# A change to a kernel

A Trainium2 kernel in Tile for eight cores. Each change is traced through the code before it is run; then its result is given, and at the end why.

## The inputs

From the reference program:

~~~python
kernel_name = 'mk_adaln_d1_jaxref_r8_7ec6e3'
~~~

The reference program's inputs, by name, type and shape, before any split over the cores:

~~~text
L0_attn_hidden_states: bfloat16 [4, 1024, 256]
L0_attn_W_qkv: bfloat16 [256, 8192]
L0_attn_W_z: bfloat16 [256, 4096]
L0_attn_W_b: bfloat16 [256, 32]
L0_attn_W_a: bfloat16 [256, 32]
L0_attn_conv_w: bfloat16 [8192, 4]
L0_attn_conv_b: bfloat16 [8192]
L0_attn_dt_bias: bfloat16 [32]
L0_attn_A_log: bfloat16 [32]
L0_attn_norm_gamma: bfloat16 [128]
L0_attn_W_out: bfloat16 [4096, 256]
L0_ffn_w_gate_up: bfloat16 [2048, 256]
L0_ffn_w_down: bfloat16 [256, 1024]
L0_c: bfloat16 [4, 256]
L0_wmod: bfloat16 [256, 1536]
~~~

## The kernel

This version passes the check below. Parts that the changes do not touch are left out, as marked.

~~~python
import concourse.bass as bass
from concourse import mybir
from concourse.kernels.custom_comms import collective
BF = mybir.dt.bfloat16
F32 = mybir.dt.float32
A = mybir.AluOpType
F = mybir.ActivationFunctionType
BIG = 30000.0
NH = 16
NC = 8
def input_shard_spec():
    b = ("core_a", "core_b")
    return {
        "L0_attn_hidden_states": (b, None, None),
        "L0_c": (b, None),
        "L0_attn_W_z": (None, "hbm"),
        "L0_attn_W_b": (None, "hbm"),
        "L0_attn_W_a": (None, "hbm"),
        "L0_attn_W_out": ("hbm", None),
        "L0_attn_dt_bias": ("hbm",),
        "L0_attn_A_log": ("hbm",),
    }
def kernel(tc, ins, outs):
    nc = tc.nc
    V, S, G, T, D = nc.vector, nc.scalar, nc.gpsimd, nc.tensor, nc.sync
    half = nc.sync.partition_id() % 2
    x_d, c_d = ins["L0_attn_hidden_states"], ins["L0_c"]
    wqkv, cw, cb = ins["L0_attn_W_qkv"], ins["L0_attn_conv_w"], ins["L0_attn_conv_b"]
    part_d = nc.dram_tensor("part_d", [1024, 256], BF)
    red_d = nc.dram_tensor("red_d", [512, 256], BF)
    fin_d = nc.dram_tensor("fin_d", [512, 256], BF)
    all_d = nc.dram_tensor("all_d", [4096, 256], BF)
    import contextlib
    with contextlib.ExitStack() as es:
        pool = lambda name, bufs=1, **k: es.enter_context(tc.tile_pool(name=name, bufs=bufs, **k))
        cp = pool("const")
        dr = pool("dr", 1, space=bass.MemoryType.DRAM)
        drp = pool("drp", 2, space=bass.MemoryType.DRAM)
        ps = pool("ps", 2, space=bass.MemoryType.PSUM)
        PSN = {"x": 3, "b": 2, "y": 2}
        def psum(tag, dt=F32, cols=512):
            return ps.tile([128, cols], dt, name=tag, tag=tag, bufs=PSN[tag])
        nwp = pool("nw")
        I32 = mybir.dt.int32
        def rsqrt(out, x, n):
            t = nwp.tile([128, 32], I32, name="nw_t", bufs=2)
            u = nwp.tile([128, 32], F32, name="nw_u", bufs=2)
            V.tensor_scalar(t[:, 0:n], x.bitcast(I32), 1, None, A.logical_shift_right)
            V.tensor_scalar(t[:, 0:n], t[:, 0:n], -1.0, 1597463007.0, A.mult, A.add)
            y = t[:, 0:n].bitcast(F32)
            for it in range(3):
                V.tensor_tensor(u[:, 0:n], y, y, A.mult)
                V.scalar_tensor_tensor(u[:, 0:n], u[:, 0:n], -0.5, x, A.mult, A.mult)
                V.scalar_tensor_tensor(out if it == 2 else y, u[:, 0:n], 1.5, y, A.add, A.mult)
        def weave(*items):
            live = [[g, float(n), 0, bg] for g, n, bg in [(i + (False,))[:3] for i in items]]
            while any(not l[3] for l in live):
                l = min(live, key=lambda l: (l[2] + 1) / l[1])
                try:
                    next(l[0])
                    l[2] += 1
                except StopIteration:
                    live.remove(l)
        def chain(*gens):
            for g in gens:
                yield from g
        ident = cp.tile([128, 128], BF, name="ident")
        ident_f = cp.tile([128, 128], F32, name="ident_f")
        upper = cp.tile([128, 128], BF, name="upper")
        ones_b = cp.tile([128, 128], BF, name="ones_b")
        cbv = cp.tile([128, 128], BF, name="cbv")
        onehot = lambda c: ident[:, c:c + 1].to_broadcast([128, 128])
        TT = [cp.tile([128, NH, 128], BF, name=f"TT{i}") for i in range(2)]
        WS = [cp.tile([128, NH, 128], BF, name=f"W{i}") for i in range(2)]
        mask16 = cp.tile([128, 4, 16], BF, name="mask16")
        Y0 = [cp.tile([128, 8, 4, 32], BF, name=f"Y0_{i}") for i in range(2)]
        Yd = [cp.tile([128, 576], BF, name=f"Yd_{i}") for i in range(2)]
        Y2d = cp.tile([128, 576], BF, name="Y2d")
        rnP = cp.tile([128, 128], F32, name="rnP")
        rstP = cp.tile([128, 128], F32, name="rstP")
        ssb = ps.tile([128, 512], F32, name="ssb", tag="ss", bufs=1)
        e_d = [dr.tile([128, NH, 128], BF, name=f"e_d{n}") for n in range(NC)]
        cT = cp.tile([128, 2], BF, name="cT")
        wqk = cp.tile([128, 2, 2048], BF, name="wqk")
        wv = cp.tile([128, 2, 2048], BF, name="wv")
        wz = cp.tile([128, 2, 2048], BF, name="wz")
        wout = cp.tile([128, NH, 256], BF, name="wout")
        cwf = cp.tile([128, 32, 4], F32, name="cwf")
        cbqf = cp.tile([128, 16], F32, name="cbqf")
        hT = cp.tile([128, 2, 1027], BF, name="hT")
        modc = cp.tile([128, 4, 2], F32, name="modc")
        gbB = cp.tile([128, 256], BF, name="gbB")
        tails = cp.tile([128, 32, 3], BF, name="tails")
        diag = cp.tile([128, 64, 128], BF, name="diag")
        diagv = cp.tile([128, 64, 128], BF, name="diagv")
        gamC = cp.tile([128, 128], F32, name="gamC")
        dj = cp.tile([128, 128], BF, name="dj")
        rows_d = dr.tile([128, 4, 2, 128], BF, name="rows_d")
        expg_d = dr.tile([128, 128], BF, name="expg_d")
        es2 = contextlib.ExitStack()
        stg = es2.enter_context(tc.tile_pool(name="stg", bufs=2))
        QK, VT, AT, PT, KT, RQ, D2, OG = {}, {}, {}, {}, {}, {}, {}, {}
        def proj_raw(w, t, t0, s):
            dst = stg.tile([128, 2, 259], BF, name="raw", bufs=4)
            pr = psum("y")
            for j in range(2):
                for k in range(2):
                    T.matmul(pr[:, 256 * j:256 * j + 256], lhsT=w[:, k, (t + j) * 128:(t + j) * 128 + 128],
                             rhs=hT[:, k, 3 + s * 256:3 + s * 256 + 256], start=(k == 0), stop=(k == 1))
            tl = tails[:, t0 + t:t0 + t + 2, :]
            G.tensor_copy(dst[:, :, 0:3], tl)
            S.copy(dst[:, :, 3:259], pr[:].rearrange("p (a b) -> p a b", a=2))
            if s < 3:
                G.tensor_copy(tl, dst[:, :, 256:259])
            return dst
        def proj_qk(s):
            qk = stg.tile([128, 16, 256], BF, name="qk", bufs=3)
            QK[s] = qk
            raws = {}
            def conv(t):
                pc = psum("y")
                for j in range(2):
                    for i in range(4):
                        T.matmul(pc[:, 256 * j:256 * j + 256], lhsT=diag[:, 4 * (t + j) + i, :], rhs=raws[t][:, j, 3 - i:259 - i], start=(i == 0), stop=(i == 3))
                for j in range(2):
                    S.activation(qk[:, t + j, :], pc[:, 256 * j:256 * j + 256], F.Silu, bias=cbqf[:, t + j:t + j + 1])
            def norm(t):
                sq = stg.tile([128, 2, 256], BF, name="sqk", bufs=1)
                V.tensor_tensor(sq[:], qk[:, t:t + 2, :], qk[:, t:t + 2, :], A.mult)
                for j in range(2):
                    for cc in range(2):
                        c0 = 64 + cc * 16 + t + j
                        T.matmul(ssb[:, c0:c0 + 1], lhsT=sq[:, j, cc * 128:cc * 128 + 128], rhs=ones_b[:, 0:1], start=True, stop=True)
            for t in range(0, 20, 2):
                if t < 16:
                    raws[t] = proj_raw(wqk, t, 0, s)
                    yield
                if s == 0 and t < 16:
                    for i in range(8):
                        V.tensor_scalar(diag[:, 4 * t + i, :], ident[:], cwf[:, t + i // 4, i % 4:i % 4 + 1], None, A.mult)
                if 2 <= t <= 16:
                    conv(t - 2)
                    yield
                if t >= 4:
                    norm(t - 4)
            yield
            rn0 = stg.tile([128, 2, 16], F32, name="rn0", bufs=1)
            rn1 = stg.tile([128, 2, 16], F32, name="rn1", bufs=1)
            rq = stg.tile([128, 2, 2, 8], F32, name="rq", bufs=3)
            RQ[s] = rq
            pn = ssb[:, 64:96].rearrange("p (a b) -> p a b", a=2)
            V.tensor_scalar(rn0[:, :, 0:8], pn[:, :, 0:8], 128.0, 128e-6, A.mult, A.add)
            V.tensor_scalar(rn0[:, :, 8:16], pn[:, :, 8:16], 1e-6, None, A.add)
            rsqrt(rn1[:].rearrange("p a b -> p (a b)"), rn0[:].rearrange("p a b -> p (a b)"), 32)
            V.tensor_copy(rq[:, 0, :, :], rn1[:, :, 0:8])
            V.tensor_tensor(rq[:, 1, :, :], rn1[:, :, 0:8], rn1[:, :, 0:8], A.mult)
            V.tensor_copy(rnP[:, 0:16].rearrange("p (a b) -> p a b", a=2), rn1[:, :, 8:16])
            yield
            prt = ssb[:, 128:256]
            T.transpose(prt, rnP[:], ident_f[:])
            rT = stg.tile([128, 128], BF, name="rT", bufs=1)
            V.tensor_copy(rT[:], prt)
            yield
            for cc in range(2):
                for t in range(0, 8, 4):
                    pb = psum("y")
                    for j in range(4):
                        T.matmul(pb[:, j * 128:j * 128 + 128], lhsT=onehot(cc * 8 + t + j), rhs=rT[:], start=True, stop=True)
                    kk = qk[:, 8 + t:12 + t, cc * 128:cc * 128 + 128]
                    V.tensor_tensor(kk, kk, pb[:].rearrange("p (a b) -> p a b", a=4), A.mult)
                    yield
        with tc.tile_pool(name="setup", bufs=1) as sp:
            cbq = sp.tile([128, 16], BF, name="cbq")
            ones_f = sp.tile([128, 128], F32, name="ones_f")
            upper_f = sp.tile([128, 128], F32, name="upper_f")
            mask_t = sp.tile([128, 64], F32, name="mask_t")
            mask_u = sp.tile([128, 64], F32, name="mask_u")
            mask_big = sp.tile([128, 128], BF, name="mask_big")
            wab = sp.tile([128, 2, 32], BF, name="wab")
            cwq = sp.tile([128, 32, 4], BF, name="cwq")
            gam = sp.tile([128, 1], BF, name="gam")
            gamf = sp.tile([128, 1], F32, name="gamf")
            dtb = sp.tile([128, NH], BF, name="dtb")
            alb = sp.tile([128, NH], BF, name="alb")
            wmod = sp.tile([128, 2, 1536], BF, name="wmod")
            xt = sp.tile([128, 8, 256], BF, name="xt")
            D.dma_start(out=cT[:], in_=c_d[0:1, :].rearrange("o (k p) -> p (o k)", p=128))
            S.dma_start(out=xt[:], in_=x_d[0, :, :].rearrange("(t p) d -> p t d", p=128))
            D.dma_start(out=wmod[:], in_=ins["L0_wmod"][:, :].rearrange("(k p) n -> p k n", p=128))
            for j in range(2):
                D.dma_start(out=wqk[:, :, 1024 * j:1024 * j + 1024],
                            in_=wqkv[:, bass.ds(half * 1024 + 2048 * j, 1024)].rearrange("(k p) n -> p k n", p=128))
                D.dma_start(out=cwq[:, 8 * j:8 * j + 8, :],
                            in_=cw[bass.ds(half * 1024 + 2048 * j, 1024), :].rearrange("(t p) k -> p t k", p=128))
                D.dma_start(out=cbq[:, 8 * j:8 * j + 8],
                            in_=cb[bass.ds(half * 1024 + 2048 * j, 1024)].rearrange("(t p) -> p t", p=128))
            S.dma_start(out=wab[:, :, 0:16], in_=ins["L0_attn_W_a"][:, :].rearrange("(k p) n -> p k n", p=128))
            S.dma_start(out=wab[:, :, 16:32], in_=ins["L0_attn_W_b"][:, :].rearrange("(k p) n -> p k n", p=128))
            S.dma_start(out=dtb[:], in_=ins["L0_attn_dt_bias"][:].unsqueeze(0).to_broadcast([128, NH]))
            S.dma_start(out=alb[:], in_=ins["L0_attn_A_log"][:].unsqueeze(0).to_broadcast([128, NH]))
            S.dma_start(out=gam[:], in_=ins["L0_attn_norm_gamma"][:].unsqueeze(1))
            D.dma_start(out=cwq[:, 16:32, :], in_=cw[bass.ds(half * 2048 + 4096, 2048), :].rearrange("(t p) k -> p t k", p=128))
            D.dma_start(out=wv[:], in_=wqkv[:, bass.ds(half * 2048 + 4096, 2048)].rearrange("(k p) n -> p k n", p=128))
            D.dma_start(out=wout[:], in_=ins["L0_attn_W_out"][:, :].rearrange("(h p) n -> p h n", p=128))
            D.dma_start(out=wz[:], in_=ins["L0_attn_W_z"][:, :].rearrange("(k p) n -> p k n", p=128))
            G.memset(ones_f[:], 1.0)
            G.affine_select(out=ident_f[:], in_=ones_f[:], pattern=[[-1, 128]], compare_op=A.is_equal, fill=0.0, base=0, channel_multiplier=1)
# ... lines 208 to 211 left out
            for t in (tails, rnP, rstP, *Y0, *Yd, Y2d):
                G.memset(t[:], 0.0)
            V.tensor_copy(ident[:], ident_f[:])
            V.tensor_copy(upper[:], upper_f[:])
            V.memset(ones_b[:], 1.0)
            V.memset(hT[:, :, 0:3], 0.0)
            V.memset(cbv[:], 0.0)
            D.dma_start(out=cbv[0:16, :], in_=cb[bass.ds(half * 2048 + 4096, 2048)].rearrange("(h c) -> h c", c=128))
            V.tensor_scalar(mask_big[:], upper[:], BIG, -BIG, A.mult, A.add)
            for el, er in (TT, WS):
                V.tensor_copy(el[:], ident[:].unsqueeze(1).to_broadcast([128, NH, 128]))
                V.tensor_copy(er[:], mask_big[:].unsqueeze(1).to_broadcast([128, NH, 128]))
            sc = sp.tile([128, 2], BF, name="sc")
            S.activation(sc[:], cT[:], F.Silu)
            scb = sp.tile([128, 2, 128], BF, name="scb")
            V.tensor_copy(scb[:], sc[:].unsqueeze(2).to_broadcast([128, 2, 128]))
            st = sp.tile([128, 8, 6], F32, name="st")
            mv = sp.tile([128, 8, 2], F32, name="mv")
            rs = sp.tile([128, 8], F32, name="rs")
            rs0 = sp.tile([128, 8], F32, name="rs0")
            for t in range(8):
                V.bn_stats(st[:, t, :], xt[:, t, :])
                V.bn_aggr(mv[:, t, :], st[:, t, :])
            V.tensor_scalar(rs0[:], mv[:, :, 1], 1e-5, None, A.add)
            rsqrt(rs[:], rs0[:], 8)
            pm = psum("x")
            for m, blk in enumerate((0, 1, 3, 4)):
                for k2 in range(2):
                    col = m * 2 + k2
                    for k in range(2):
                        T.matmul(pm[:, col:col + 1], lhsT=wmod[:, k, blk * 256 + k2 * 128: blk * 256 + k2 * 128 + 128], rhs=sc[:, k:k + 1],
                                 start=(k == 0), stop=(k == 1))
            V.tensor_copy(modc[:].rearrange("p a b -> p (a b)"), pm[:, 0:8])
            V.tensor_scalar(modc[:, 1, :], modc[:, 1, :], 1.0, None, A.add)
            V.tensor_scalar(modc[:, 3, :], modc[:, 3, :], 1.0, None, A.add)
            xn = sp.tile([128, 8, 256], BF, name="xn")
# ... lines 248 to 259 left out
            def gates():
# ... lines 261 to 265 left out
                ab = sp.tile([128, 8, 32], F32, name="ab")
# ... lines 267 to 269 left out
                eA = sp.tile([128, NH], F32, name="eA")
                yield
                S.activation(eA[:], alb[:], F.Exp)
                ax = sp.tile([128, 8, 32], F32, name="ax")
# ... lines 274 to 278 left out
                gg = sp.tile([128, 8, NH], F32, name="gg")
# ... lines 280 to 286 left out
                Gt = sp.tile([128, 128], F32, name="Gt")
                Ct = sp.tile([128, 128], F32, name="Ct")
                lb = sp.tile([128, 8, NH], F32, name="lb")
# ... lines 290 to 293 left out
                djf = sp.tile([128, 128], F32, name="djf")
# ... lines 295 to 300 left out
                rows = sp.tile([128, 4, 2, 128], BF, name="rows")
# ... lines 302 to 306 left out
                expg = sp.tile([128, 128], BF, name="expg")
# ... lines 308 to 315 left out
                g0 = sp.tile([128, 512], F32, name="g0")
                g1 = sp.tile([128, 512], F32, name="g1")
# ... lines 318 to 325 left out
                ga5 = sp.tile([128, 256], F32, name="ga5")
# ... lines 327 to 333 left out
        w1 = es2.enter_context(tc.tile_pool(name="w1", bufs=2))
        So = w1.tile([128, NH, 128], BF, name="Sst", bufs=1)
        def decay(ns):
            for n in ns:
# ... lines 338 to 340 left out
                et = stg.tile([128, NH, 128], BF, name="pP", bufs=4)
# ... lines 342 to 350 left out
        def proj_v(s):
            if s not in VT:
                VT[s] = [stg.tile([128, NH, 128], BF, name="vt", bufs=3) for _ in range(2)]
            vt = VT[s]
            rv = {}
            def conv(q, cc):
                pv = psum("y")
                for j in range(4):
                    r = rv[2 * q + j // 2]
                    T.matmul(pv[:, j * 128:j * 128 + 128], lhsT=onehot(4 * q + j), rhs=cbv[:], start=True, stop=False)
                    for i in range(4):
                        c0 = 3 + cc * 128 - i
                        T.matmul(pv[:, j * 128:j * 128 + 128], lhsT=r[:, j % 2, c0:c0 + 128], rhs=diagv[:, 16 * q + 4 * j + i, :],
                                 start=False, stop=(i == 3))
                S.activation(vt[cc][:, 4 * q:4 * q + 4, :].rearrange("p a b -> p (a b)"), pv[:], F.Silu)
            for q in range(5):
                for u in range(2):
                    if q < 4:
                        rv[2 * q + u] = proj_raw(wv, 4 * q + 2 * u, 16, s)
                        yield
                    if q > 0:
                        conv(q - 1, u)
                        yield
        def prep(s, cc):
            n = 2 * s + cc
            tk = slice(cc * 128, cc * 128 + 128)
            qk = QK[s]
            at = stg.tile([128, NH, 128], BF, name="at", bufs=2)
            pP = stg.tile([128, NH, 128], BF, name="pP", bufs=4)
            AT[n], PT[n] = at, pP
            ee = w1.tile([128, NH, 128], BF, name="ee", bufs=2)
            D.dma_start(out=ee[:], in_=e_d[n][:, :, :])
            for g in range(4):
                pk = psum("b")
                for w in range(2):
                    for j in range(2):
                        kh = 2 * g + j
                        T.matmul(pk[:, (2 * w + j) * 128:(2 * w + j) * 128 + 128], lhsT=qk[:, 8 + kh, tk], rhs=qk[:, 8 * (1 - w) + kh, tk], start=True, stop=True)
                kks = w1.tile([128, 2, 2, 128], BF, name="kks", bufs=2)
                S.copy(kks[:].rearrange("p a b c -> p (a b c)"), pk[:])
                e4 = ee[:, 4 * g:4 * g + 4, :].rearrange("p (a b) c -> p a b c", b=2)
                for w, dst in ((0, at), (1, pP)):
                    V.tensor_tensor(dst[:, 4 * g:4 * g + 4, :].rearrange("p (a b) c -> p a b c", b=2),
                                    kks[:, w, :, :].unsqueeze(2).to_broadcast([128, 2, 2, 128]), e4, A.mult)
                yield
        zt = stg.tile([128, NH, 128], BF, name="at", bufs=2)
        d2 = [[dr.tile([NH, 129, 128], BF, name=f"d2_{w}{cc}") for cc in range(2)] for w in range(2)]
# ... lines 398 to 401 left out
        def inv(s):
            d1 = [drp.tile([NH, 129, 128], BF, name=f"d1{cc}") for cc in range(2)]
            a32 = w1.tile([128, 32, 32], BF, name="a32", bufs=1)
            diag32 = [[4128, 64], [128, 32], [1, 32]]
            for cc in range(2):
                D.dma_start(out=d1[cc][:, 0:128, :].rearrange("h p c -> p h c"), in_=AT[2 * s + cc][:])
                v = d1[cc][:, :, :]
                D.dma_start(out=a32[64 * cc:64 * cc + 64, :, :], in_=bass.AP(v.tensor, v.offset, diag32))
            a16 = w1.tile([128, 2, 16, 16], BF, name="a16", bufs=1)
            t16 = w1.tile([128, 2, 16, 16], F32, name="t16", bufs=1)
            tmp = w1.tile([128, 2, 16, 16], BF, name="tmp16", bufs=1)
            G.memset(t16[:], 0.0)
            G.memset(t16[:].rearrange("p u a b -> p u (a b)")[:, :, ::17], 1.0)
            yield
            for u in range(2):
                us = slice(16 * u, 16 * u + 16)
                G.tensor_copy(a16[:, u, :, :], a32[:, us, us])
            G.memset(a32[:, 0:16, 16:32], 0.0)
            G.memset(a32[:, 16:32, 0:16], 0.0)
            yield
            for j in range(15):
                n = 15 - j
                G.tensor_tensor(tmp[:, :, :n, :j + 1], a16[:, :, j, j + 1:].unsqueeze(3).to_broadcast([128, 2, n, j + 1]),
                                t16[:, :, j:j + 1, :j + 1].to_broadcast([128, 2, n, j + 1]), A.mult)
                G.tensor_tensor(t16[:, :, j + 1:, :j + 1], t16[:, :, j + 1:, :j + 1], tmp[:, :, :n, :j + 1], A.subtract)
                yield
            for w in range(2):
                for u in range(2):
                    us = slice(16 * u, 16 * u + 16)
                    G.tensor_copy(a32[:, us, us], t16[:, u, :, :] if w == 0 else t16[:, u, :, :].rearrange("p a b -> p b a"))
                for cc in range(2):
                    v = d2[w][cc][:, :, :]
                    D.dma_start(out=bass.AP(v.tensor, v.offset, diag32), in_=a32[64 * cc:64 * cc + 64, :, :])
            yield
        def merge(s, cc):
            tt, at, W = TT[cc], AT[2 * s + cc], WS[cc]
            D.dma_start(out=W[:], in_=d2[0][cc][:, 0:128, :].rearrange("h p c -> p h c"))
            D.dma_start(out=tt[:], in_=d2[1][cc][:, 0:128, :].rearrange("h p c -> p h c"))
            yield
            MM = lambda out, lhsT, rhs: T.matmul(out, lhsT=lhsT, rhs=rhs, start=True, stop=True)
            for step in range(6):
                for g8 in range(2):
                    half_step(step, g8, tt, at, W, MM)
                    yield
        def half_step(step, g8, tt, at, W, MM):
            b = [slice(32 * r, 32 * r + 32) for r in range(4)]
            hs = slice(g8 * 8, g8 * 8 + 8)
# ... lines 449 to 493 left out
            elif step == 4:
# ... lines 495 to 498 left out
                V.tensor_copy(y2v[64:128, :, :], v4[64:128, :, :])
            else:
                p5 = psum("b")
                v5 = p5[:].rearrange("p (h c) -> p h c", h=8)
                for i, h in enumerate(hd):
                    MM(v5[:, i, :], y2[:, 64 * i:64 * i + 128], tt[:, h, 64:128])
                V.tensor_scalar(tt[0:64, hs, 64:128], v5[0:64, :, :], -1.0, None, A.mult)
        def seq(s, cc):
            n = 2 * s + cc
# ... lines 508 to 510 left out
            ktok = w1.tile([128, 8, 128], BF, name="ktok", bufs=1)
            if n < NC - 1:
                pt = psum("x", BF, 1024)
                for kh in range(8):
                    T.transpose(pt[:, kh * 128:kh * 128 + 128], qk[:, 8 + kh, tk], ident[:])
                V.tensor_copy(ktok[:].rearrange("p a b -> p (a b)"), pt[:])
            kgs, qgs, kds, rrs, uus, tzs = {}, {}, {}, {}, {}, {}
            def st0(q):
                kv = slice(2 * q, 2 * q + 2)
                if n < NC - 1:
                    kd = w1.tile([128, 4, 128], BF, name="kd", bufs=2)
                    kds[q] = kd
                    for h2 in range(2):
                        c0 = n * NH + 4 * q + h2
                        G.tensor_tensor(kd[:, h2:4:2, :], ktok[:, kv, :], dj[:, c0:c0 + 3:2].unsqueeze(2).to_broadcast([128, 2, 128]), A.mult)
                if n == 0:
                    return
                bb = w1.tile([128, 4, 128], BF, name="bb", bufs=3)
                D.dma_start(out=bb[:], in_=expg_d[n * NH + 4 * q:n * NH + 4 * q + 4, :].unsqueeze(0).to_broadcast([128, 4, 128]))
                b4 = bb[:].rearrange("p (a b) c -> p a b c", b=2)
                kg = kgs[q] = w1.tile([128, 4, 128], BF, name="kg", bufs=2)
                qg = qgs[q] = w1.tile([128, 4, 128], BF, name="qg", bufs=2)
                V.tensor_tensor(kg[:].rearrange("p (a b) c -> p a b c", b=2),
                                qk[:, 8 + 2 * q:10 + 2 * q, tk].unsqueeze(2).to_broadcast([128, 2, 2, 128]), b4, A.mult)
                V.tensor_tensor(qg[:].rearrange("p (a b) c -> p a b c", b=2),
                                qk[:, 2 * q:2 * q + 2, tk].unsqueeze(2).to_broadcast([128, 2, 2, 128]), b4, A.mult)
            def st1(q):
                if n == 0:
                    return
                p1 = psum("x")
                for j in range(4):
                    T.matmul(p1[:, j * 128:j * 128 + 128], lhsT=kgs[q][:, j, :], rhs=So[:, 4 * q + j, :], start=True, stop=True)
                rr = rrs[q] = w1.tile([128, 4, 128], BF, name="rr", bufs=2)
                V.tensor_tensor(rr[:], vt[:, 4 * q:4 * q + 4, :], p1[:].rearrange("p (a b) -> p a b", a=4), A.subtract)
            def stz(q):
                pz = psum("x")
                for j in range(4):
                    h = 4 * q + j
                    for k in range(2):
                        T.matmul(pz[:, j * 128:j * 128 + 128], lhsT=wz[:, k, h * 128:h * 128 + 128],
                                 rhs=hT[:, k, 3 + n * 128:3 + n * 128 + 128], start=(k == 0), stop=(k == 1))
                tz = tzs[q] = w1.tile([128, 4, 128], BF, name="tz", bufs=1)
                S.activation(tz[:].rearrange("p a b -> p (a b)"), pz[:], F.Tanh, scale=0.5)
            def st2(q):
                p2 = psum("x")
                for j in range(4):
                    T.matmul(p2[:, j * 128:j * 128 + 128], lhsT=tt[:, 4 * q + j, :],
                             rhs=rrs[q][:, j, :] if n > 0 else vt[:, 4 * q + j, :], start=True, stop=True)
                uu = uus[q] = w1.tile([128, 4, 128], BF, name="uu", bufs=2)
                S.copy(uu[:].rearrange("p a b -> p (a b)"), p2[:])
            def st3(q):
                hs = slice(4 * q, 4 * q + 4)
                uu = uus[q]
                p4 = psum("x")
                for j in range(4):
                    h = 4 * q + j
                    if n > 0:
                        T.matmul(p4[:, j * 128:j * 128 + 128], lhsT=So[:, h, :], rhs=qgs[q][:, j, :], start=True, stop=False)
                    T.matmul(p4[:, j * 128:j * 128 + 128], lhsT=uu[:, j, :], rhs=pP[:, h, :], start=(n == 0), stop=True)
                sq = w1.tile([128, 4, 128], BF, name="osq", bufs=1)
                S.activation(sq[:].rearrange("p a b -> p (a b)"), p4[:], F.Square)
                og = ogs[q] = w1.tile([128, 4, 128], BF, name="og", bufs=6)
                V.scalar_tensor_tensor(og[:].rearrange("p a b -> p (a b)"), tzs[q][:].rearrange("p a b -> p (a b)"), 1.0, p4[:], A.add, A.mult)
                if n < NC - 1:
                    p3 = psum("x")
                    for j in range(4):
                        T.matmul(p3[:, j * 128:j * 128 + 128], lhsT=kds[q][:, j, :], rhs=uu[:, j, :], start=True, stop=True)
                    if n > 0:
                        for j in range(4):
                            h = 4 * q + j
                            V.scalar_tensor_tensor(So[:, h, :], So[:, h, :], gamC[:, n * NH + h:n * NH + h + 1], p3[:, j * 128:j * 128 + 128], A.mult, A.add)
                    else:
                        V.tensor_copy(So[:, hs, :].rearrange("p a b -> p (a b)"), p3[:])
                return sq
            def st4(q, sq):
                for j in range(4):
                    c0 = (n % 2) * 16 + 4 * q + j
                    T.matmul(ssb[:, c0:c0 + 1], lhsT=sq[:, j, :], rhs=ones_b[:, 0:1], start=True, stop=True)
            st0(0)
            yield
            prev = None
            for q in range(4):
                if q < 3:
# ... lines 594 to 596 left out
                stz(q)
                if prev is not None:
                    st4(q - 1, prev)
                yield
                st2(q)
                yield
                prev = st3(q)
# ... lines 604 to 606 left out
        def fin(n):
            rq, og = RQ[n // 2], OG[n]
            cc = n % 2
            rst0 = w1.tile([128, 8, 2], F32, name="rst0", bufs=1)
            c0 = cc * 16
            V.tensor_tensor(rst0[:], ssb[:, c0:c0 + 16].rearrange("p (a b) -> p a b", b=2), rq[:, 1, cc, :].unsqueeze(2).to_broadcast([128, 8, 2]), A.mult)
            r2 = rst0[:].rearrange("p a b -> p (a b)")
            V.tensor_scalar(r2, r2, 1.0 / 128, 1e-6, A.mult, A.add)
            rst1 = w1.tile([128, 8, 2], F32, name="rst1", bufs=1)
            rsqrt(rst1[:].rearrange("p a b -> p (a b)"), r2, 16)
            V.tensor_tensor(rstP[:, 0:16].rearrange("p (a b) -> p a b", b=2), rst1[:], rq[:, 0, cc, :].unsqueeze(2).to_broadcast([128, 8, 2]), A.mult)
            yield
            prt = ssb[:, 128:256]
            T.transpose(prt, rstP[:], ident_f[:])
            rT = w1.tile([128, 128], BF, name="rT", bufs=1)
            V.tensor_copy(rT[:], prt)
            d3 = drp.tile([16, 128], BF, name="d3")
            D.dma_start(out=d3[:, :], in_=rT[0:16, :])
            for _ in range(4):
                yield
            for q in range(4):
                hs = slice(4 * q, 4 * q + 4)
                rb = w1.tile([128, 4, 128], BF, name="bb", bufs=3)
                D.dma_start(out=rb[:], in_=d3[4 * q:4 * q + 4, :].unsqueeze(0).to_broadcast([128, 4, 128]))
                V.tensor_tensor(og[q][:], og[q][:], rb[:], A.mult)
                yield
            po = ssb[:, 256:512]
            for h in range(NH):
                T.matmul(po, lhsT=og[h // 4][:, h % 4, :], rhs=wout[:, h, :], start=(h == 0), stop=(h == NH - 1))
            ob = w1.tile([128, 256], BF, name="ob", bufs=1)
            S.copy(ob[:], po)
            D.dma_start(out=part_d[n * 128:n * 128 + 128, :], in_=ob[:])
            yield
        HP = 1000
        def hp(g):
            while True:
                with tc.high_priority(offset=HP):
                    try:
                        next(g)
                    except StopIteration:
                        return
                yield
        MG = 13
        weave((decay((0, 1)), 8))
        weave((chain(prep(0, 0), prep(0, 1)), 1))
        weave((inv(0), 18), (decay(range(2, 8)), 24), (chain(proj_qk(1), proj_v(0)), 46))
        weave((hp(merge(0, 0)), MG), (hp(merge(0, 1)), MG))
        for s in range(4):
            if s < 3:
                C = chain(proj_qk(s + 2), proj_v(s + 1)) if s < 2 else proj_v(s + 1)
                nC = 46 if s < 2 else 20
                weave((seq(s, 0), 18), (hp(chain(prep(s + 1, 0), prep(s + 1, 1))), 8), (C, nC * 3, True))
                weave((seq(s, 1), 18), (hp(inv(s + 1)), 18), (fin(2 * s), 12), (C, nC * 3, True))
                weave((hp(merge(s + 1, 0)), MG), (hp(merge(s + 1, 1)), MG), (fin(2 * s + 1), 12), (C, nC * 0.4))
            else:
                weave((seq(s, 0), 18))
                weave((seq(s, 1), 18), (fin(2 * s), 12))
                weave((fin(7), 1))
        collective(tc, "ReduceScatter", A.add, [[0, 1], [2, 3], [4, 5], [6, 7]], [part_d[:, :]], [red_d[:, :]])
        es2.close()
        wgu = es.enter_context(tc.tile_pool(name="ffnp", bufs=1))
        x1 = wgu.tile([128, 4, 256], F32, name="x1")
        xh = wgu.tile([128, 4, 256], BF, name="xh")
        rd = wgu.tile([128, 4, 256], BF, name="rd")
        D.dma_start(out=xh[:], in_=x_d[0, bass.ds(half * 512, 512), :].rearrange("(t p) d -> p t d", p=128))
        D.dma_start(out=rd[:], in_=red_d[:, :].rearrange("(t p) d -> p t d", p=128))
        V.tensor_tensor(x1[:], xh[:], rd[:], A.add)
        h2T = wgu.tile([128, 2, 512], BF, name="h2T")
        st = wgu.tile([128, 4, 6], F32, name="st2")
        mv = wgu.tile([128, 4, 2], F32, name="mv2")
        rs = wgu.tile([128, 4], F32, name="rs2")
        rs0 = wgu.tile([128, 4], F32, name="rs02")
        for t in range(4):
            V.bn_stats(st[:, t, :], x1[:, t, :])
            V.bn_aggr(mv[:, t, :], st[:, t, :])
        V.tensor_scalar(rs0[:], mv[:, :, 1], 1e-5, None, A.add)
        rsqrt(rs[:], rs0[:], 4)
        for t in range(4):
            xn = wgu.tile([128, 256], BF, name="xn2")
            V.tensor_scalar(xn[:], x1[:, t, :], mv[:, t, 0:1], rs[:, t:t + 1], A.subtract, A.mult)
            pt = psum("x", BF, 1024)
            for k in range(2):
                T.transpose(pt[:, k * 128:k * 128 + 128], xn[:, k * 128:k * 128 + 128], ident[:])
            for k in range(2):
                V.tensor_scalar(h2T[:, k, t * 128:t * 128 + 128], pt[:, k * 128:k * 128 + 128],
                                modc[:, 3, k:k + 1], modc[:, 2, k:k + 1], A.mult, A.add)
        wdT = wgu.tile([128, 8, 256], BF, name="wdT")
        wd_n = wgu.tile([128, 2, 1024], BF, name="wd_n")
        D.dma_start(out=wd_n[:], in_=ins["L0_ffn_w_down"][:, :].rearrange("(k p) n -> p k n", p=128))
        for i in range(8):
            pt = psum("x", BF, 1024)
            for k in range(2):
                T.transpose(pt[:, k * 128:k * 128 + 128], wd_n[:, k, i * 128:i * 128 + 128], ident[:])
            V.tensor_tensor(wdT[:, i, :], pt[:, 0:256], gbB[:], A.mult)
        hh = wgu.tile([128, 8, 512], BF, name="hh")
        for i in range(8):
            wg = []
            for u in range(2):
                wn = wgu.tile([128, 256], BF, name=f"wn{u}", bufs=2)
                D.dma_start(out=wn[:], in_=ins["L0_ffn_w_gate_up"][u * 1024 + i * 128:u * 1024 + i * 128 + 128, :])
                pt = psum("x", BF, 1024)
                for k in range(2):
                    T.transpose(pt[:, k * 128:k * 128 + 128], wn[:, k * 128:k * 128 + 128], ident[:])
                wt = wgu.tile([128, 256], BF, name=f"wt{u}", bufs=2)
                V.tensor_copy(wt[:], pt[:, 0:256])
                pgu = psum("x")
                for k in range(2):
                    T.matmul(pgu[:], lhsT=wt[:, k * 128:k * 128 + 128], rhs=h2T[:, k, :], start=(k == 0), stop=(k == 1))
                wg.append(pgu)
            sg = wgu.tile([128, 512], BF, name="sg", bufs=2)
            S.activation(sg[:], wg[0][:], F.Silu)
            V.tensor_tensor(hh[:, i, :], sg[:], wg[1][:], A.mult)
        fo = wgu.tile([128, 4, 256], BF, name="fo")
        for t in range(4):
            pf = psum("y")
            for i in range(8):
                T.matmul(pf[:, 0:256], lhsT=hh[:, i, t * 128:t * 128 + 128], rhs=wdT[:, i, :], start=(i == 0), stop=(i == 7))
            V.tensor_tensor(fo[:, t, :], x1[:, t, :], pf[:, 0:256], A.add)
        D.dma_start(out=fin_d[:, :].rearrange("(t p) d -> p t d", p=128), in_=fo[:])
        collective(tc, "AllGather", A.bypass, [list(range(8))], [fin_d[:, :]], [all_d[:, :]])
        D.dma_start(out=outs[0][:, :, :].rearrange("b s d -> (b s) d"), in_=all_d[:, :])
~~~

## The check

Each version is built for the chip and then run in the instruction-level simulator with its race detector on. The run must end, and the outputs must be finite and agree with the reference within bounds. A version can fail by a data race, a semaphore race, a deadlock, NaN or inf, wrong values, a read of memory that it has not written, or a refusal by the build. The simulator fills memory that was never written with NaN and refuses most reads of bytes that still belong to an earlier tile. Tile gives a tile its slot at its first write; tiles of one tag take their slots in the order in which the code first writes them, while other ready work may be reordered; a deadlock over slots is found when the kernel is built. The race detector takes semaphore waits and drains, with what follows from them, as order. Queue order serves between TensorE's matmuls and transposes, except in the row-tile case below; on another engine it does not order a compute instruction's write after an earlier compute instruction's read, whatever the distance. It also counts as data races, when nothing orders them, two engines on one PSUM bank and 32-partition quadrant, reads included; two matmuls from different row tiles of one tiling mode into one bank and quadrant; and two Pool instructions in which different Q7 cores both read or both write the same 16 partitions, the cores being counted from each operand's start partition. A wait on an engine's compute instruction covers its earlier compute instructions. Most reads of SBUF or PSUM bytes last written under another tensor's name are refused, padding included.

## Change 1, to the kernel above

~~~diff
--- before.py
+++ after.py
@@ -1,6 +1,8 @@
 import concourse.bass as bass
 from concourse import mybir
-from concourse.kernels.custom_comms import collective
+from concourse.libnrt import PhysicalAddress
+from concourse.kernels.custom_comms.operand import DstId, remote_transfer
+from concourse.kernels.custom_comms.subchip_allgather import NODE, plan
 BF = mybir.dt.bfloat16
 F32 = mybir.dt.float32
 A = mybir.AluOpType
@@ -27,9 +29,6 @@
     x_d, c_d = ins["L0_attn_hidden_states"], ins["L0_c"]
     wqkv, cw, cb = ins["L0_attn_W_qkv"], ins["L0_attn_conv_w"], ins["L0_attn_conv_b"]
     part_d = nc.dram_tensor("part_d", [1024, 256], BF)
-    red_d = nc.dram_tensor("red_d", [512, 256], BF)
-    fin_d = nc.dram_tensor("fin_d", [512, 256], BF)
-    all_d = nc.dram_tensor("all_d", [4096, 256], BF)
     import contextlib
     with contextlib.ExitStack() as es:
         pool = lambda name, bufs=1, **k: es.enter_context(tc.tile_pool(name=name, bufs=bufs, **k))
@@ -52,6 +51,18 @@
                 V.tensor_tensor(u[:, 0:n], y, y, A.mult)
                 V.scalar_tensor_tensor(u[:, 0:n], u[:, 0:n], -0.5, x, A.mult, A.mult)
                 V.scalar_tensor_tensor(out if it == 2 else y, u[:, 0:n], 1.5, y, A.add, A.mult)
+        def weave(*items):
+            live = [[g, float(n), 0, bg] for g, n, bg in [(i + (False,))[:3] for i in items]]
+            while any(not l[3] for l in live):
+                l = min(live, key=lambda l: (l[2] + 1) / l[1])
+                try:
+                    next(l[0])
+                    l[2] += 1
+                except StopIteration:
+                    live.remove(l)
+        def chain(*gens):
+            for g in gens:
+                yield from g
         def weave(*items):
             live = [[g, float(n), 0, bg] for g, n, bg in [(i + (False,))[:3] for i in items]]
             while any(not l[3] for l in live):
@@ -97,7 +108,7 @@
         dj = cp.tile([128, 128], BF, name="dj")
         rows_d = dr.tile([128, 4, 2, 128], BF, name="rows_d")
         expg_d = dr.tile([128, 128], BF, name="expg_d")
-        es2 = contextlib.ExitStack()
+        es2 = es
         stg = es2.enter_context(tc.tile_pool(name="stg", bufs=2))
         QK, VT, AT, PT, KT, RQ, D2, OG = {}, {}, {}, {}, {}, {}, {}, {}
         def proj_raw(w, t, t0, s):
@@ -637,6 +648,105 @@
             S.copy(ob[:], po)
             D.dma_start(out=part_d[n * 128:n * 128 + 128, :], in_=ob[:])
             yield
+        view = lambda t, a, b: t[:, a:b, :].rearrange("p a b -> p (a b)")
+        wnat = view(diag, 0, 32).rearrange("p (t d) -> p t d", t=16)
+        wdn = view(diag, 32, 48).rearrange("p (k n) -> p k n", k=2)
+        wdT = view(diag, 48, 64).rearrange("p (i d) -> p i d", i=8)
+        x1 = view(diagv, 0, 16).bitcast(F32).rearrange("p (i d) -> p i d", i=4)
+        h2T = view(diagv, 16, 24).rearrange("p (k n) -> p k n", k=2)
+        xn2 = view(diagv, 24, 32).rearrange("p (i d) -> p i d", i=4)
+        xh = view(diagv, 32, 40).rearrange("p (i d) -> p i d", i=4)
+        own = view(diagv, 40, 48).rearrange("p (i d) -> p i d", i=4)
+        sgs = view(diagv, 48, 54).rearrange("p (i d) -> p i d", i=2)
+        hh = wv[:].rearrange("p a b -> p (a b)")
+        wguT = wqk
+        def ffn_weights():
+            D.dma_start(out=wnat, in_=ins["L0_ffn_w_gate_up"][:, :].rearrange("(t p) d -> p t d", p=128))
+            D.dma_start(out=wdn, in_=ins["L0_ffn_w_down"][:, :].rearrange("(k p) n -> p k n", p=128))
+            yield
+            for i in range(0, 16, 4):
+                pt = psum("y", BF, 1024)
+                for k in range(2):
+                    for j in range(4):
+                        T.transpose(pt[:, (4 * k + j) * 128:(4 * k + j) * 128 + 128], wnat[:, i + j, k * 128:k * 128 + 128], ident[:])
+                S.copy(wguT[:, :, i * 128:i * 128 + 512], pt[:].rearrange("p (k n) -> p k n", k=2))
+                yield
+            for i in range(0, 8, 4):
+                pt = psum("y", BF, 1024)
+                for j in range(4):
+                    for k in range(2):
+                        T.transpose(pt[:, (2 * j + k) * 128:(2 * j + k) * 128 + 128], wdn[:, k, (i + j) * 128:(i + j) * 128 + 128], ident[:])
+                V.tensor_tensor(wdT[:, i:i + 4, :], pt[:].rearrange("p (i d) -> p i d", i=4), gbB[:].unsqueeze(1).to_broadcast([128, 4, 256]), A.mult)
+                yield
+        chip = [list(range(8))]
+        same = plan(2, 0) == plan(2, 1)
+        def exchange(dst, src):
+            with tc.collective(replica_groups=chip, shared_outs=[dst], sems=2) as cc:
+                passed = cc.remote_sem_update_broadcast(cc.sems[1]).ins
+                for arm in tc.SwitchCoreId([mybir.EngineType.Pool], n=NODE if same else 4 * NODE):
+                    me = plan(2, arm.node_id_4 & 1)[arm.pa.phys]
+                    to = me.writes[1 - me.rank]
+                    pa = PhysicalAddress.from_phys(to.dst)
+                    cc.remote_dma_fused([remote_transfer(dst_ids=[DstId(rid=pa.rid, pnc=pa.pnc)], dma_engine_mask=to.engines,
+                                                         remote_sem=cc.sems[0].sem, src=src(me.rank), dst=dst)])
+                cc.wait_inc(cc.sems[0], 8, acquire=[dst])
+                cc.wait_inc(cc.sems[1], passed.remote_sem_inc(), acquire=[dst])
+        def ffn(i0, ni, recv):
+            N = 128 * ni
+            for i in range(i0, i0 + ni):
+                D.dma_start(out=own[:, i, :], in_=part_d[bass.ds(half * 128 + i * 256, 128), :])
+            st = w1.tile([128, 3, 6], F32, name="st2", bufs=1)
+            mv = w1.tile([128, 3, 2], F32, name="mv2", bufs=1)
+            rs = w1.tile([128, 3], F32, name="rs2", bufs=1)
+            rs0 = w1.tile([128, 3], F32, name="rs02", bufs=1)
+            for i in range(ni):
+                V.tensor_tensor(x1[:, i0 + i, :], xh[:, i0 + i, :], own[:, i0 + i, :], A.add)
+                V.tensor_tensor(x1[:, i0 + i, :], x1[:, i0 + i, :], recv[:, i, :], A.add)
+                V.bn_stats(st[:, i, :], x1[:, i0 + i, :])
+                V.bn_aggr(mv[:, i, :], st[:, i, :])
+            yield
+            V.tensor_scalar(rs0[:, 0:ni], mv[:, 0:ni, 1], 1e-5, None, A.add)
+            rsqrt(rs[:, 0:ni], rs0[:, 0:ni], ni)
+            for i in range(ni):
+                V.tensor_scalar(xn2[:, i0 + i, :], x1[:, i0 + i, :], mv[:, i, 0:1], rs[:, i:i + 1], A.subtract, A.mult)
+            yield
+            for k in range(2):
+                pt = psum("b", BF, 1024)
+                for i in range(ni):
+                    T.transpose(pt[:, i * 128:i * 128 + 128], xn2[:, i0 + i, k * 128:k * 128 + 128], ident[:])
+                V.tensor_scalar(h2T[:, k, i0 * 128:i0 * 128 + N], pt[:, 0:N], modc[:, 3, k:k + 1], modc[:, 2, k:k + 1], A.mult, A.add)
+            yield
+            hv = hh[:, i0 * 1024:i0 * 1024 + 8 * N].rearrange("p (i n) -> p i n", i=8)
+            step = 2 if ni == 1 else 1
+            for i in range(0, 8, step):
+                pgu = [psum("y"), psum("y")]
+                for u in range(2):
+                    for j in range(step):
+                        c0 = u * 1024 + (i + j) * 128
+                        for k in range(2):
+                            T.matmul(pgu[u][:, j * N:j * N + N], lhsT=wguT[:, k, c0:c0 + 128], rhs=h2T[:, k, i0 * 128:i0 * 128 + N], start=(k == 0), stop=(k == 1))
+                sg = sgs[:, (i // step) % 2, 0:step * N]
+                S.activation(sg, pgu[0][:, 0:step * N], F.Silu)
+                V.tensor_tensor(hv[:, i:i + step, :].rearrange("p a b -> p (a b)"), sg, pgu[1][:, 0:step * N], A.mult)
+                yield
+            fo = w1.tile([128, 3, 256], BF, name="fo", bufs=1)
+            FO[i0] = fo
+            for i in range(ni):
+                pf = psum("b")
+                for j in range(8):
+                    T.matmul(pf[:, 0:256], lhsT=hv[:, j, i * 128:i * 128 + 128], rhs=wdT[:, j, :], start=(j == 0), stop=(j == 7))
+                V.tensor_tensor(fo[:, i, :], x1[:, i0 + i, :], pf[:, 0:256], A.add)
+                yield
+        FO = {}
+        def gather(dst, src, i0, ni):
+            with tc.collective(replica_groups=chip, shared_outs=[dst], sems=1) as cc:
+                inc = cc.remote_dma_broadcast_einops(dst, src, remote_sem=cc.sems[0], repeat="R p f -> S p R f")
+                cc.wait_inc(cc.sems[0], inc, acquire=[dst])
+            for r in range(8):
+                o = outs[0][r // 2, :, :].rearrange("(i h p) d -> h p i d", h=2, p=128)[r % 2, :, i0:i0 + ni, :]
+                (D if r % 2 else S).dma_start(out=o, in_=dst[:, r, :].rearrange("p (i d) -> p i d", i=ni))
+        R1 = stg.tile([128, 3, 256], BF, name="R1", bufs=1)
+        R2 = stg.tile([128, 1, 256], BF, name="R2", bufs=1)
         HP = 1000
         def hp(g):
             while True:
@@ -653,75 +763,23 @@
         weave((hp(merge(0, 0)), MG), (hp(merge(0, 1)), MG))
         for s in range(4):
             if s < 3:
-                C = chain(proj_qk(s + 2), proj_v(s + 1)) if s < 2 else proj_v(s + 1)
-                nC = 46 if s < 2 else 20
+                C = chain(proj_qk(s + 2), proj_v(s + 1)) if s < 2 else chain(proj_v(s + 1), ffn_weights())
+                nC = 46 if s < 2 else 27
                 weave((seq(s, 0), 18), (hp(chain(prep(s + 1, 0), prep(s + 1, 1))), 8), (C, nC * 3, True))
                 weave((seq(s, 1), 18), (hp(inv(s + 1)), 18), (fin(2 * s), 12), (C, nC * 3, True))
                 weave((hp(merge(s + 1, 0)), MG), (hp(merge(s + 1, 1)), MG), (fin(2 * s + 1), 12), (C, nC * 0.4))
             else:
-                weave((seq(s, 0), 18))
-                weave((seq(s, 1), 18), (fin(2 * s), 12))
+                for i in range(4):
+                    D.dma_start(out=xh[:, i, :], in_=x_d[0, bass.ds(half * 128 + i * 256, 128), :])
+                pv = part_d[:, :].rearrange("(i h p) d -> h p i d", h=2, p=128)
+                exchange(R1[:], lambda rank: pv[1 - rank, :, 0:3, :])
+                f1 = ffn(0, 3, R1)
+                weave((seq(s, 0), 18), (f1, 30, True))
+                weave((seq(s, 1), 18), (fin(2 * s), 12), (f1, 18))
                 weave((fin(7), 1))
-        collective(tc, "ReduceScatter", A.add, [[0, 1], [2, 3], [4, 5], [6, 7]], [part_d[:, :]], [red_d[:, :]])
-        es2.close()
-        wgu = es.enter_context(tc.tile_pool(name="ffnp", bufs=1))
-        x1 = wgu.tile([128, 4, 256], F32, name="x1")
-        xh = wgu.tile([128, 4, 256], BF, name="xh")
-        rd = wgu.tile([128, 4, 256], BF, name="rd")
-        D.dma_start(out=xh[:], in_=x_d[0, bass.ds(half * 512, 512), :].rearrange("(t p) d -> p t d", p=128))
-        D.dma_start(out=rd[:], in_=red_d[:, :].rearrange("(t p) d -> p t d", p=128))
-        V.tensor_tensor(x1[:], xh[:], rd[:], A.add)
-        h2T = wgu.tile([128, 2, 512], BF, name="h2T")
-        st = wgu.tile([128, 4, 6], F32, name="st2")
-        mv = wgu.tile([128, 4, 2], F32, name="mv2")
-        rs = wgu.tile([128, 4], F32, name="rs2")
-        rs0 = wgu.tile([128, 4], F32, name="rs02")
-        for t in range(4):
-            V.bn_stats(st[:, t, :], x1[:, t, :])
-            V.bn_aggr(mv[:, t, :], st[:, t, :])
-        V.tensor_scalar(rs0[:], mv[:, :, 1], 1e-5, None, A.add)
-        rsqrt(rs[:], rs0[:], 4)
-        for t in range(4):
-            xn = wgu.tile([128, 256], BF, name="xn2")
-            V.tensor_scalar(xn[:], x1[:, t, :], mv[:, t, 0:1], rs[:, t:t + 1], A.subtract, A.mult)
-            pt = psum("x", BF, 1024)
-            for k in range(2):
-                T.transpose(pt[:, k * 128:k * 128 + 128], xn[:, k * 128:k * 128 + 128], ident[:])
-            for k in range(2):
-                V.tensor_scalar(h2T[:, k, t * 128:t * 128 + 128], pt[:, k * 128:k * 128 + 128],
-                                modc[:, 3, k:k + 1], modc[:, 2, k:k + 1], A.mult, A.add)
-        wdT = wgu.tile([128, 8, 256], BF, name="wdT")
-        wd_n = wgu.tile([128, 2, 1024], BF, name="wd_n")
-        D.dma_start(out=wd_n[:], in_=ins["L0_ffn_w_down"][:, :].rearrange("(k p) n -> p k n", p=128))
-        for i in range(8):
-            pt = psum("x", BF, 1024)
-            for k in range(2):
-                T.transpose(pt[:, k * 128:k * 128 + 128], wd_n[:, k, i * 128:i * 128 + 128], ident[:])
-            V.tensor_tensor(wdT[:, i, :], pt[:, 0:256], gbB[:], A.mult)
-        hh = wgu.tile([128, 8, 512], BF, name="hh")
-        for i in range(8):
-            wg = []
-            for u in range(2):
-                wn = wgu.tile([128, 256], BF, name=f"wn{u}", bufs=2)
-                D.dma_start(out=wn[:], in_=ins["L0_ffn_w_gate_up"][u * 1024 + i * 128:u * 1024 + i * 128 + 128, :])
-                pt = psum("x", BF, 1024)
-                for k in range(2):
-                    T.transpose(pt[:, k * 128:k * 128 + 128], wn[:, k * 128:k * 128 + 128], ident[:])
-                wt = wgu.tile([128, 256], BF, name=f"wt{u}", bufs=2)
-                V.tensor_copy(wt[:], pt[:, 0:256])
-                pgu = psum("x")
-                for k in range(2):
-                    T.matmul(pgu[:], lhsT=wt[:, k * 128:k * 128 + 128], rhs=h2T[:, k, :], start=(k == 0), stop=(k == 1))
-                wg.append(pgu)
-            sg = wgu.tile([128, 512], BF, name="sg", bufs=2)
-            S.activation(sg[:], wg[0][:], F.Silu)
-            V.tensor_tensor(hh[:, i, :], sg[:], wg[1][:], A.mult)
-        fo = wgu.tile([128, 4, 256], BF, name="fo")
-        for t in range(4):
-            pf = psum("y")
-            for i in range(8):
-                T.matmul(pf[:, 0:256], lhsT=hh[:, i, t * 128:t * 128 + 128], rhs=wdT[:, i, :], start=(i == 0), stop=(i == 7))
-            V.tensor_tensor(fo[:, t, :], x1[:, t, :], pf[:, 0:256], A.add)
-        D.dma_start(out=fin_d[:, :].rearrange("(t p) d -> p t d", p=128), in_=fo[:])
-        collective(tc, "AllGather", A.bypass, [list(range(8))], [fin_d[:, :]], [all_d[:, :]])
-        D.dma_start(out=outs[0][:, :, :].rearrange("b s d -> (b s) d"), in_=all_d[:, :])
+                exchange(R2[:], lambda rank: pv[1 - rank, :, 3:4, :])
+                g1 = view(diag, 0, 48).rearrange("p (r f) -> p r f", r=8)
+                gather(g1, FO[0][:].rearrange("p a b -> p (a b)"), 0, 3)
+                weave((ffn(3, 1, R2), 1))
+                g2 = wz[:, 0, :].rearrange("p (r f) -> p r f", r=8)
+                gather(g2, FO[3][:, 0, :], 3, 1)
~~~

### Trace

1. The diff, in order.
- Imports: `collective` goes; `PhysicalAddress`, `DstId`, `remote_transfer`, `NODE` and `plan` come in.
- `red_d`, `fin_d` and `all_d` go; `part_d` stays.
- `weave` and `chain`: the same text is defined a second time.
- `es2 = es`: `stg` and later `w1` stay open to the end.
- Views: `wnat`, `wdn`, `wdT` on `diag`; `x1`, `h2T`, `xn2`, `xh`, `own`, `sgs` on `diagv`; `hh` on `wv`; `wguT` is `wqk`.
- `ffn_weights`: two loads, transposes in PSUM tag "y", copies to `wguT` and `wdT`.
- `exchange`: remote DMA, two semaphores, waits of 8 and `passed.remote_sem_inc()`.
- `ffn`: new `w1` tags `st2`, `mv2`, `rs2`, `rs02`, `fo`; PSUM tags "b" and "y".
- `gather`: remote broadcast, then eight output DMAs.
- `R1`, `R2`: new `stg` tags.
- Schedule: `ffn_weights` after `proj_v(3)`; the s=3 branch runs the FFN; the old tail and pool `ffnp` go.

2. The second `weave` and `chain` equal the first, so rebinding them changes no behaviour. The three dropped DRAM tensors have no reader left, since the old tail goes with them.

3. Do the views fit their hosts? `diag` has 64 slices of 128 elements. `wnat` takes 32 slices = 4096 = 16×256; `wdn` 16 = 2048 = 2×1024; `wdT` 16 = 2048 = 8×256. In `diagv`, `x1` takes 16 slices = 2048 bf16 = 1024 fp32 = 4×256, and `h2T`, `xn2`, `xh`, `own` take 1024 each. `sgs` takes 768 = 2×384. `hh` has 4096: `ffn(0,3)` uses 0 to 3071, `ffn(3,1)` uses 3072 to 4095. None of these views overlaps another on one host.

4. Are the old contents finished with? The last `diag` and `wqk` readers are in `proj_qk(3)`, which belongs to the chain of s=1. The last `diagv` and `wv` readers are in `proj_v(3)`, which precedes `ffn_weights` in the chain of s=2. That C is a foreground item of the merge weave, so it is exhausted before s=3. Tile's access history orders these same-tensor rewrites, and the names read are the names written.

5. The weight layout. At i=0, `pt[:, (4 * k + j) * 128:...]` holds gate rows j transposed for half k, and the copy splits 1024 columns as k=2, n=512, into `wguT[:, :, 0:512]`. The last trip, i=12, fills 1536 to 2047. The down half writes `(2 * j + k) * 128`, giving d = 256 per j, multiplied by `gbB`. A BF tile of 1024 columns is 2 KiB, one bank. PSUM goes to ScalarE or VectorE with a single PSUM input, which is legal.

6. PSUM in `ffn`. `pgu = [psum("y"), psum("y")]` takes both slots of "y", written in code order, each freed by its Silu or product. In the one-block call, `step` is 2 and N = 128, so two groups share a bank at columns 0 and 128. Each group runs k=0 then k=1 before the next starts. The Trainium skill (PSUM page) says a start clears the bank's written bits and leaves data alone; the first group is already complete, so nothing is lost. Banks: x 3, b 2, y 2, ss 1, total 8, as before.

7. Rows. `half * 128 + i * 256` for i=0, half=1 is row 128; `pv[1 - rank, :, 0:3, :]` uses row i·256+h·128+p, the same split. The first exchange needs n=0..5; fin(5) ends in the merge weave of s=2. The last part, i=3, needs n=6 and 7, and `fin(7)` is exhausted before `exchange(R2[:], ...)`. The output view uses `r % 2` as h and `r // 2` as batch; the exchange's `pv[1 - rank, ...]` matches if `me.rank` agrees with `half`; `plan` is not printed.

8. Exchange semaphores. Eight is awaited on `cc.sems[0]`, and the broadcast's own count on `cc.sems[1]`; two semaphores keep the increments apart. What `to.engines` delivers per transfer is not printed, so the 8 cannot be derived here. `acquire=[dst]` ties R1's readers to both waits. No printed line shows a mix-up.

9. The one-slot `fo`. FO[0] is read by the first `gather` before FO[3] is first written, and that gather does not depend on `ffn(3,1)`, so there is no cycle. `FO[3][:, 0, :]` is the slice written. `g1` is 48 slices of `diag` = 6144 = 8×768, clear of `wdT`; `g2` is 2048 = 8×256 in `wz`, whose last reader is `stz` in seq(3,1).

10. Space. `es2.close()` and `ffnp` are gone, while `stg` and `w1`, live together, both grow. Does the w1-phase total still fit? Bytes per partition, padded to 32:
- `const`: five small tiles 1536; TT and WS 16384; mask16 128; Y0 4096; Yd and Y2d 3456; rnP and rstP 1024; cT 32; wqk, wv, wz, wout 32768; cwf 512; cbqf 64; hT 4128; modc 32; gbB 512; tails 192; diag and diagv 32768; gamC and dj 768. Sum 98400.
- `nw`: 512.
- `stg` before: raw 4224, qk 24576, sqk 1024, rn0 and rn1 256, rq 384, rT 256, vt 12288, pP 16384, at 8192. Sum 67584.
- `w1` before: Sst 4096, ee 8192, kks 2048, a32 2048, a16 1024, t16 2048, tmp16 1024, ktok 2048, kd 2048, bb 3072, kg 2048, qg 2048, rr 2048, tz 1024, uu 2048, osq 1024, og 6144, rst0 and rst1 128, rT 256, ob 512. Sum 44928.
The old total is 98400+512+67584+44928 = 211424.

11. The limit: the Trainium skill's SBUF page gives 224 KiB active less 16 KiB of descriptor scratch, about 208 KiB, that is 212992. The old kernel leaves 1568 bytes, consistent with its passing. Additions: R1 1536 and R2 512 in `stg`; st2 96, mv2 32, rs2 32, rs02 32, fo 1536 in `w1`. Growth is 3776, and the new total is 215200, over by 2208.

12. Can something take that back? The `setup` pool closes before `w1` opens, so it adds nothing and gives nothing. No printed buffer count is reduced, and the removed `ffnp` sat outside this peak because `es2.close()` preceded it. Unseen lines in `half_step` and `seq` are unchanged and could only add. Without padding, the new tiles still add 3760 bytes; raw, hT and cT shed only about 130. The overrun stands, given a limit of 208 KiB; the skill's "about" leaves some doubt.

13. Weighing. Data flow, aliases, PSUM and slot order close on printed lines. The exchange counts rest on unprinted helpers. The space overrun is met first, at build, on every schedule: the forecast is that the build finds no room for the tiles.

Verdict before the run: the build refuses it (chance of passing: 33 in 100).

### Result

The version was refused by the build.

~~~text
ValueError: Not enough space for pool "w1" with 45.5625 kb per partition, max_allocated=0 in MemoryType.SB. There was 43.25 kb per partition left
Pool allocated at kernel.py:385
~~~

## Trying a fix

Steps 10 to 12 found this: `w1` asks 45.5625 kb, exactly their 44928 plus 1728 bytes, against 43.25 kb left, so 2368 bytes are missing. Moving only `R1` and `fo` into `diagv` frees 3072 without touching any buffer count: slices 54 to 60 are unused, and `own` is dead after `x1`.

~~~diff
--- before.py
+++ after.py
@@ -730,5 +730,5 @@
                 V.tensor_tensor(hv[:, i:i + step, :].rearrange("p a b -> p (a b)"), sg, pgu[1][:, 0:step * N], A.mult)
                 yield
-            fo = w1.tile([128, 3, 256], BF, name="fo", bufs=1)
+            fo = own[:, i0:i0 + ni, :]
             FO[i0] = fo
             for i in range(ni):
@@ -746,5 +746,5 @@
                 o = outs[0][r // 2, :, :].rearrange("(i h p) d -> h p i d", h=2, p=128)[r % 2, :, i0:i0 + ni, :]
                 (D if r % 2 else S).dma_start(out=o, in_=dst[:, r, :].rearrange("p (i d) -> p i d", i=ni))
-        R1 = stg.tile([128, 3, 256], BF, name="R1", bufs=1)
+        R1 = view(diagv, 54, 60).rearrange("p (i d) -> p i d", i=3)
         R2 = stg.tile([128, 1, 256], BF, name="R2", bufs=1)
         HP = 1000
@@ -773,5 +773,5 @@
                     D.dma_start(out=xh[:, i, :], in_=x_d[0, bass.ds(half * 128 + i * 256, 128), :])
                 pv = part_d[:, :].rearrange("(i h p) d -> h p i d", h=2, p=128)
-                exchange(R1[:], lambda rank: pv[1 - rank, :, 0:3, :])
+                exchange(R1, lambda rank: pv[1 - rank, :, 0:3, :])
                 f1 = ffn(0, 3, R1)
                 weave((seq(s, 0), 18), (f1, 30, True))
@@ -780,5 +780,5 @@
                 exchange(R2[:], lambda rank: pv[1 - rank, :, 3:4, :])
                 g1 = view(diag, 0, 48).rearrange("p (r f) -> p r f", r=8)
-                gather(g1, FO[0][:].rearrange("p a b -> p (a b)"), 0, 3)
+                gather(g1, FO[0].rearrange("p a b -> p (a b)"), 0, 3)
                 weave((ffn(3, 1, R2), 1))
                 g2 = wz[:, 0, :].rearrange("p (r f) -> p r f", r=8)
~~~

`w1` falls to 44.0625 kb and the space left rises to 44.75 kb, so the pool fits with 704 bytes over. `own` rows 0 to 2 and 3 stay apart, so the second `ffn` does not touch the first gather's source. `R1` now receives into bytes of `diagv` that `proj_v(3)` read, which the shared destination must order. The count 8 and the unprinted `plan` could still hide a second fault. Chance of passing: 66 in 100.

The patched version passed the check.

The pass confirms that the build now finds room for `w1`; it was not run on a chip. The patch cures the fault: the tiles take less SBUF, and the early exchange and the overlapped FFN stay. It gives up only the separate buffers of `R1` and `fo`. "slices 54 to 60 are unused" holds among the views alone, since `proj_v` reads all 64 slices. `R2` could go to slices 60 to 62; no hunk was tested alone.

## Why change 1 failed

The deciding rule, that a pool must fit the space left per partition, comes from the message. Before the change, by the message's limit, 46336 bytes would have been left for the 44928 of `w1`, a spare of 1408; growth of 3776 in `stg` and `w1` together exceeds it. `es2 = es` is not the cause: both pools were already open together at this peak.

On a chip. The build refuses this version, so no program exists and nothing reaches a chip.

The trace in hindsight. The forecast was right. Steps 10 to 12 decided it.

Step 11, "leaves 1568 bytes" and "over by 2208", is false: the space that the message reports gives 1408 and 2368. The difference of 160 bytes comes from no printed tile.

Step 12, "still add 3760 bytes", is false: unpadded, 72+24+12+12+1536+2048 = 3704.

The refusal settles step 12's doubt about the limit, and does not test step 8's count of 8 or step 7's rank mapping, which rest on unprinted helpers. The patched version keeps both and passed the check.

To carry over. When a change adds tiles to pools that are open together near the SBUF limit, add up every tag times its bufs in bytes against the spare, counting the growth of each earlier pool as a loss for the pool opened last.
